# A change to a kernel

A Trainium2 kernel in raw Bass. Each change is traced through the code before it is run; then its result is given, and at the end why.

## The inputs

From the reference program:

~~~python
kernel_name = 'mk_xattn_ffn_d2_seqx_r4_46dfd6'
~~~

The reference program's inputs, by name, type and shape:

~~~text
x: float32 [2, 1024, 256]
ctx_768: float32 [2, 77, 192]
L0_xattn_Wq: float32 [256, 1024]
L0_xattn_Wk: float32 [192, 1024]
L0_xattn_Wv: float32 [192, 1024]
L0_xattn_Wo: float32 [1024, 256]
L0_xattn_bo: float32 [256]
L0_xattn_q_down: float32 [256, 32]
L0_xattn_q_up: float32 [32, 1024]
L0_xattn_q_alpha: float32 [1]
L0_xattn_k_down: float32 [192, 32]
L0_xattn_k_up: float32 [32, 1024]
L0_xattn_k_alpha: float32 [1]
L0_xattn_v_down: float32 [192, 32]
L0_xattn_v_up: float32 [32, 1024]
L0_xattn_v_alpha: float32 [1]
L0_xattn_o_down: float32 [1024, 32]
L0_xattn_o_up: float32 [32, 256]
L0_xattn_o_alpha: float32 [1]
L0_xattn_Wk_ipa: float32 [192, 1024]
L0_xattn_Wv_ipa: float32 [192, 1024]
L0_ffn_Wr1: float32 [256, 64]
L0_ffn_br1: float32 [64]
L0_ffn_Wr2: float32 [64, 8]
L0_ffn_br2: float32 [8]
L0_ffn_Ws1: float32 [256, 1024]
L0_ffn_bs1: float32 [1024]
L0_ffn_Ws2: float32 [1024, 256]
L0_ffn_bs2: float32 [256]
L0_ffn_We1: float32 [8, 256, 1024]
L0_ffn_be1: float32 [8, 1024]
L0_ffn_We2: float32 [8, 1024, 256]
L0_ffn_be2: float32 [8, 256]
L1_xattn_Wq: float32 [256, 256]
L1_xattn_bq: float32 [256]
L1_xattn_Wk: float32 [256, 192]
L1_xattn_bk: float32 [256]
L1_xattn_Wv: float32 [256, 192]
L1_xattn_bv: float32 [256]
L1_xattn_Wo: float32 [256, 256]
L1_xattn_bo: float32 [256]
L1_ffn_router_w: float32 [256, 8]
L1_ffn_w_in: float32 [8, 256, 256]
L1_ffn_b_in: float32 [8, 256]
L1_ffn_w_out: float32 [8, 256, 256]
L1_ffn_b_out: float32 [8, 256]
~~~

## The kernel

This version passes the check below. Parts that the changes do not touch are left out, as marked.

~~~python
import math
from contextlib import ExitStack
import concourse.bass as bass
from concourse import mybir
FP = mybir.dt.float32
FR = mybir.dt.float32r
I32 = mybir.dt.int32
ALU = mybir.AluOpType
ACT = mybir.ActivationFunctionType
AX = mybir.AxisListType
P = 128
NB, SEQ, D = 2, 1024, 256
TOK = NB * SEQ
NT = TOK // P
DK = D // P
KEYS, IPA, DC = 77, 4, 192
CP, CK = 96, 2
RANK = 32
E, TOPK = 8, 2
TOKEN, GATE, ROW = D, D + 1, D + 2
ST = 256
# ... lines 22 to 27 left out
LOW = 32
SPLIT = LOW + 1
class Layer:
    def __init__(self, n, heads, dh, segments, lora, hid, shared, func):
        self.n, self.heads, self.dh, self.segments = n, heads, dh, segments
        self.lora, self.hid, self.shared, self.func = lora, hid, shared, func
        self.scale = dh ** -0.5
        self.by_head = len(segments) == 1
        self.hp = P // dh
        self.groups = heads // self.hp
        self.n_g = self.hp * KEYS
        self.cols = heads * KEYS
        self.chunks = -(-self.cols // P)
# ... lines 41 to 43 left out
        self.c0 = [g * self.n_g // P for g in range(self.groups)]
# ... lines 45 to 47 left out
        self.tiles = ROUTED + self.sh_tiles
LAYERS = [
# ... lines 50 to 54 left out
class Stage:
    def __init__(self, sync, tensor, gpsimd, vector, scalar, evacuated):
        self.sync, self.tensor, self.gpsimd, self.vector, self.scalar = sync, tensor, gpsimd, vector, scalar
        self.evacuated = evacuated
# ... lines 59 to 84 left out
def wait(eng, sem, value):
    if not isinstance(value, int) or value > 0:
        eng.wait_ge(sem, value)
# ... lines 88 to 99 left out
    def load(self, sp):
        sp.dma_start(self.g.X[:], self.x.rearrange("(t p) d -> p t d", p=P)).then_inc(self.s_x, 16)
    def zero_slots(self, sp):
        rows = self.g.xs.rearrange("(a p) d -> p a d", p=P)
        sp.wait_ge(self.s_zf, 3)
        for a in range(0, rows.shape[1], 2):
            sp.dma_start(rows[:, a:a + 2, :], self.g.zero[:]).then_inc(self.g.s_zeroed, 16)
        for acc in self.g.acc[1:]:
            rows = acc[0:TOK].rearrange("(a p) d -> p a d", p=P)
            for a in range(0, NT, 2):
                sp.dma_start(rows[:, a:a + 2, :], self.g.zero[:, :, 0:D]).then_inc(self.g.s_zeroed, 16)
    def constants(self, pool):
        g, gp = self.g, self.nc.gpsimd
        gp.memset(g.ident[:], 0.0).then_inc(self.s_c, 1)
        gp.memset(g.before[:], 1.0).then_inc(self.s_c, 1)
        gp.memset(g.ones[:], 1.0).then_inc(self.s_c, 1)
        pool.wait_ge(self.s_c, 3)
        gp.affine_select(out=g.ident[:], in_=g.ident[:], compare_op=ALU.not_equal, fill=1.0,
                         base=0, pattern=[[-1, P]], channel_multiplier=1).then_inc(self.s_c, 1)
        gp.affine_select(out=g.before[:], in_=g.before[:], compare_op=ALU.is_gt, fill=0.0,
                         base=0, pattern=[[1, P]], channel_multiplier=-1).then_inc(self.s_c, 1)
        gp.iota(g.iota_e[:], pattern=[[0, NT], [1, E]], base=0, channel_multiplier=0,
                allow_small_or_imprecise_dtypes=True).then_inc(self.s_c, 1)
        gp.iota(g.iota_thr[:], pattern=[[0, E], [P, TOK // P]], base=0, channel_multiplier=0,
                allow_small_or_imprecise_dtypes=True).then_inc(self.s_c, 1)
        gp.iota(g.iota_tile[:], pattern=[[1, ROUTED], [0, E]], base=0, channel_multiplier=0,
                allow_small_or_imprecise_dtypes=True).then_inc(self.s_c, 1)
        gp.memset(g.zero[:, :, 0:D], 0.0).then_inc(self.s_zf, 1)
        gp.memset(g.zero[:, :, GATE:ROW], 0.0).then_inc(self.s_zf, 1)
        gp.iota(g.zero[:, :, TOKEN:GATE], pattern=[[0, 2], [1, 1]], base=TOK, channel_multiplier=1,
                allow_small_or_imprecise_dtypes=True).then_inc(self.s_zf, 1)
    def ones(self, dve):
        dve.wait_ge(self.s_c, 8)
        self.nc.vector.tensor_copy(self.g.ones_r[:], self.g.ones[:]).then_inc(self.s_st, 1)
    def tile_statistics(self, dve, t):
        if t == 0:
            dve.wait_ge(self.s_x, 16)
        self.nc.vector.bn_stats(self.g.stats[:, t, :], self.g.X[:, t, :]).then_inc(self.s_st, 1)
    def statistics(self, dve):
        g, v = self.g, self.nc.vector
        dve.wait_ge(self.s_st, 1 + NT)
        for t in range(NT):
            last = v.bn_aggr(g.mv[:, t, :], g.stats[:, t, :])
        last.then_inc(self.s_st, 1)
        dve.wait_ge(self.s_st, 2 + NT)
# ... lines 145 to 147 left out
        self.s_v, self.s_q, self.s_r = sem(tag + "_var_eps"), sem(tag + "_sqrt"), sem(tag + "_chain")
    def act(self, act):
        act.wait_ge(self.s_v, 1)
        self.nc.scalar.activation(self.g.sq[:], self.g.ve[:], ACT.Sqrt).then_inc(self.s_q, 1)
    def dve(self, dve):
        g, v, s_r = self.g, self.nc.vector, self.s_r
        v.tensor_scalar(g.ve[:], g.mv[:, :, 1], EPS, None, ALU.add).then_inc(self.s_v, 1)
        dve.wait_ge(self.s_q, 1)
        v.reciprocal(g.rstd[:], g.sq[:]).then_inc(s_r, 1)
        dve.wait_ge(s_r, 1)
        v.tensor_tensor(g.sq[:], g.rstd[:], g.rstd[:], ALU.mult).then_inc(s_r, 1)
        dve.wait_ge(s_r, 2)
        v.tensor_tensor(g.sq[:], g.sq[:], g.ve[:], ALU.mult).then_inc(s_r, 1)
        dve.wait_ge(s_r, 3)
        v.tensor_scalar(g.sq[:], g.sq[:], -0.5, 1.5, ALU.mult, ALU.add).then_inc(s_r, 1)
        dve.wait_ge(s_r, 4)
        v.tensor_tensor(g.rstd[:], g.rstd[:], g.sq[:], ALU.mult).then_inc(s_r, 1)
        dve.wait_ge(s_r, 5)
def first_setup(nc, ctx, own, g, L, w, sem, prepare):
    T = f"as{L.n}_"
    deviation = InverseDeviation(nc, g, sem, T + "ln")
    s_c, s_w = sem(T + "context_loaded"), [sem(f"{T}wk_wv_loaded{i}") for i in range(2)]
    s_q, s_lq = sem(T + "wq_wo_loaded"), sem(T + "low_rank_loaded")
    s_mask, s_zero, s_al = sem(T + "context_masked"), sem(T + "zeroed"), sem(T + "alpha")
    s_lk, s_low = sem(T + "ctx_lora"), sem(T + "ctx_lora_copied")
    s_ch, s_cl = sem(T + "context_high"), sem(T + "context_low")
    s_wh, s_wl = sem(T + "wk_wv_high"), sem(T + "wk_wv_low")
    s_kv, s_bh, s_bl = sem(T + "kv"), sem(T + "block_diagonal_high"), sem(T + "block_diagonal_low")
    s_u, s_us, s_uh, s_ul = sem(T + "low_rank"), sem(T + "wq_wo_sum"), sem(T + "wq_wo_high"), sem(T + "wq_wo_low")
    s_a, s_ahi, s_alo = sem(T + "a"), sem(T + "a_high"), sem(T + "a_low")
    s_b, s_bhi, s_blo = sem(T + "b"), sem(T + "b_high"), sem(T + "b_low")
    G, n, hp, dh = L.groups, L.n_g, L.hp, L.dh
    HD = L.heads * dh
    NC = 2 * CK
    JB = NB * KEYS
    org = KEYS - IPA
    with ExitStack() as staged:
        raw = [staged.enter_context(nc.sbuf_tensor(T + name, [P, NC, HD], FP)) for name in ("wk", "wv")]
        rh, rl = (staged.enter_context(nc.sbuf_tensor(T + name, [P, 1, 2, NC, P], FR)) for name in ("wh0", "wl0"))
    g.Bh[L.n], g.Bl[L.n] = (own.enter_context(nc.sbuf_tensor(f"{name}{L.n}", [P, NB, L.chunks, D], FR)) for name in ("B_high", "B_low"))
    sb = lambda name, shape, dt=FP: ctx.enter_context(nc.sbuf_tensor(T + name, shape, dt))
    pb = lambda name, shape: ctx.enter_context(nc.psum_tensor(T + name, shape, FP))
    wh, wl = (rh, sb("wh1", [P, 1, 2, NC, P], FR)), (rl, sb("wl1", [P, 1, 2, NC, P], FR))
    c, ci = sb("ctx", [CP, CK, NB, KEYS]), sb("ctx_ipa", [CP, CK, NB, KEYS])
    ch, cl = sb("ctx_high", [P, 1 + NC, JB], FR), sb("ctx_low", [P, 1 + NC, JB], FR)
    low = sb("low", [P, 2, JB])
    wq, wo, bo = sb("wq", [P, G, D]), sb("wo", [P, G, D]), sb("bo", [1, D])
    qh, ql = sb("qh", [P, 2, D], FR), sb("ql", [P, 2, D], FR)
    oh, ol = sb("oh", [P, G, D], FR), sb("ol", [P, G, D], FR)
    kd, vd = sb("kd", [CP, CK, RANK]), sb("vd", [CP, CK, RANK])
    qu, qd, od, ou = sb("qu", [RANK, HD]), sb("qd", [RANK, D]), sb("od", [RANK, HD]), sb("ou", [RANK, D])
    al, head0 = sb("al", [RANK, 4]), sb("head0", [1, P])
    kh, kl = sb("kh", [P, 2, NB, n], FR), sb("kl", [P, 2, NB, n], FR)
    vh, vl = sb("vh", [P, NB, sum(L.win)], FR), sb("vl", [P, NB, sum(L.win)], FR)
    ps_kv = pb("ps_kv", [P, 2, 2, 256])
    ps_u = pb("ps_u", [P, 2, 512])
    ps_a = pb("ps_a", [P, 2, 512])
    ps_b = pb("ps_b", [P, 2, 2, D])
    Ah, Al, Bh, Bl = g.Ah[L.n], g.Al[L.n], g.Bh[L.n], g.Bl[L.n]
    base = [sum(L.win[:gi]) for gi in range(G)]
    off = [base[gi] + gi * n - P * L.c0[gi] for gi in range(G)]
    b_items = [(b, c0, min(2, L.chunks - c0)) for b in range(NB) for c0 in range(0, L.chunks, 2)]
# ... lines 210 to 213 left out
    keys = lambda gi: slice(gi * n, (gi + 1) * n)
    def diagonal(gi, ks, vs):
        for hh in range(hp):
            rows, at = slice(dh * hh, dh * (hh + 1)), hh * KEYS
            for i, dst in enumerate((ks[rows, gi % 2, :, at:at + KEYS], vs[rows, :, at + off[gi]:at + off[gi] + KEYS])):
                yield dst, ps_kv[rows, gi % 2, i, 0:JB].rearrange("p (b j) -> p b j", b=NB)
    def sync(sp):
        for dst, src in small:
            sp.dma_start(dst[:], src).then_inc(s_c, 16)
        for i, s in enumerate(s_w):
            half = slice(i * HD // 2, (i + 1) * HD // 2)
            for dst, src in zip(raw, (w["wk"], w["wv"])):
                sp.dma_start(dst[:, :, half], src[:, :, half]).then_inc(s, 16)
            if i == 0:
                for dst, src in ranks:
                    sp.dma_start(dst[:], src).then_inc(s_lq, 16)
                for dst, src in outer:
                    sp.dma_start(dst[:], src).then_inc(s_q, 16)
        prepare.load(sp)
        prepare.zero_slots(sp)
    def tensor(pe):
        def keys_values(gi):
            pe.wait_ge(s_wl, 2 * (gi + 1))
            wait(pe, s_bl, gi - 1)
            for i in range(2):
                for k in range(NC):
                    j = k + 1 if k else i
                    last = product(nc, ps_kv[:, gi % 2, i, 0:JB], (wh[gi % 2][:, 0, i, k, :], wl[gi % 2][:, 0, i, k, :]),
                                   (ch[:, j, :], cl[:, j, :]), k == 0, k == NC - 1)
            last.then_inc(s_kv, 1)
        pe.wait_ge(s_c, 16 * len(small))
        pe.wait_ge(s_mask, 3)
        for i, down in enumerate((kd, vd)):
# ... lines 247 to 252 left out
        for gi in range(G):
# ... lines 254 to 268 left out
        for i, (b, c0, nch) in enumerate(b_items):
            wait(pe, s_blo, i - 1)
            for k in range(c0, c0 + nch):
# ... lines 272 to 275 left out
                for gi in over:
                    v0 = base[gi] + (k - L.c0[gi]) * P
# ... lines 278 to 280 left out
    def gpsimd(pool):
        gp = nc.gpsimd
        for zeros in (kh, kl, vh, vl):
            gp.memset(zeros[:].bitcast(FP), 0.0).then_inc(s_zero, 1)
        prepare.constants(pool)
        first = L.segments[0][1]
        gp.memset(head0[:, 0:first], 1.0).then_inc(s_zero, 1)
        gp.memset(head0[:, first:], 0.0).then_inc(s_zero, 1)
        for gi in range(G):
# ... lines 290 to 293 left out
    def vector(dve):
        v = nc.vector
        for zeros in (ch, cl):
# ... lines 297 to 309 left out
        for j, src in ((0, c[:, 0]), (1, c[:, 0]), (2, c[:, 1])):
# ... lines 311 to 318 left out
        v.tensor_scalar(ou[:], ou[:], al[:, 3:4], None, ALU.mult).then_inc(s_al, 1)
# ... lines 320 to 322 left out
        tiles = 0
        for gi in range(G):
            for r, dst in enumerate((wq, wo)):
                dve.wait_ge(s_u, 2 * gi + r + 1)
                v.tensor_tensor(dst[:, gi, :], dst[:, gi, :], ps_u[:, r, 0:D], ALU.add).then_inc(s_us, 1)
            for r, (src, high, dst) in enumerate(((wq, qh[:, gi % 2], ql[:, gi % 2]), (wo, oh[:, gi], ol[:, gi]))):
                dve.wait_ge(s_uh, 2 * gi + r + 1)
                v.tensor_tensor(dst, src[:, gi, :], high, ALU.subtract).then_inc(s_ul, 1)
            if gi + 1 < G:
                low_diagonal(gi + 1)
            for k in range(DK):
                dve.wait_ge(s_ahi, DK * gi + k + 1)
                v.tensor_tensor(Al[:, :, k, keys(gi)], ps_a[:, k, 0:NB * n].rearrange("p (b j) -> p b j", b=NB),
                                Ah[:, :, k, keys(gi)], ALU.subtract).then_inc(s_alo, 1)
# ... lines 337 to 343 left out
        for i, (b, k, nch) in enumerate(b_items):
            dve.wait_ge(s_bhi, i + 1)
            v.tensor_tensor(Bl[:, b, k:k + nch, :], ps_b[:, i % 2, 0:nch, :], Bh[:, b, k:k + nch, :], ALU.subtract).then_inc(s_blo, 1)
    def scalar(act):
        a = nc.scalar
        def high_w(gi):
            if gi % (G // 2) == 0:
                act.wait_ge(s_w[gi // (G // 2)], 32)
            wait(act, s_kv, gi - 1)
            for i in range(2):
                a.copy(wh[gi % 2][:, 0, i], raw[i][:, :, cols(gi)]).then_inc(s_wh, 1)
        def high_diagonal(gi):
            act.wait_ge(s_kv, gi + 1)
            wait(act, s_a, DK * (gi - 1))
            if gi == 0:
                act.wait_ge(s_zero, 6)
            for dst, src in diagonal(gi, kh, vh):
                last = a.copy(dst, src)
            last.then_inc(s_bh, 1)
        act.wait_ge(s_mask, 3)
        for j, src in ((0, c[:, 0]), (1, c[:, 0]), (2, c[:, 1])):
            a.copy(ch[0:CP, j], src.rearrange("p b j -> p (b j)"))
        a.copy(ch[0:CP, 3:], ci[:].rearrange("p k b j -> p k (b j)")).then_inc(s_ch, 1)
        act.wait_ge(s_al, 1)
        for i in range(2):
            act.wait_ge(s_lk, i + 1)
            a.activation(low[CP:P, i], ps_u[0:RANK, i, 0:JB], ACT.Copy, scale=al[:, 1 + i:2 + i]).then_inc(s_low, 1)
            act.wait_ge(s_low, i + 1)
            a.copy(ch[CP:P, i], low[CP:P, i]).then_inc(s_ch, 1)
# ... lines 373 to 375 left out
        for gi in range(G):
            for r, (src, dst) in enumerate(((wq, qh[:, gi % 2]), (wo, oh[:, gi]))):
                act.wait_ge(s_us, 2 * gi + r + 1)
                if r == 0:
                    wait(act, s_a, DK * (gi - 1))
                a.copy(dst, src[:, gi, :]).then_inc(s_uh, 1)
            if gi + 2 < G:
                high_w(gi + 2)
            if gi + 1 < G:
                high_diagonal(gi + 1)
            for k in range(DK):
                act.wait_ge(s_a, DK * gi + k + 1)
                a.copy(Ah[:, :, k, keys(gi)], ps_a[:, k, 0:NB * n].rearrange("p (b j) -> p b j", b=NB)).then_inc(s_ahi, 1)
        deviation.act(act)
        for i, (b, k, nch) in enumerate(b_items):
# ... lines 391 to 645 stand in the diff
    s_s, s_mx, s_sub, s_exp = sem(T + "scores"), sem(T + "max"), sem(T + "shifted"), sem(T + "exp")
    s_sum, s_inv, s_pn = sem(T + "sum"), sem(T + "inverse"), sem(T + "probs")
    s_pt, s_phi, s_plo = sem(T + "probs_transposed"), sem(T + "probs_high"), sem(T + "probs_low")
    s_o, s_res, s_bn, s_pad, s_aggr = sem(T + "out"), sem(T + "residual"), sem(T + "bn"), sem(T + "pad"), sem(T + "aggr")
    H, NS, CH = L.heads, len(L.segments), L.chunks
    sb = lambda name, shape, dt=FP: ctx.enter_context(nc.sbuf_tensor(T + name, shape, dt))
    pb = lambda name, shape: ctx.enter_context(nc.psum_tensor(T + name, shape, FP))
    xn = sb("xn", [P, 2, D])
    xh, xl = sb("xh", [P, 2, DK, P], FR), sb("xl", [P, 2, DK, P], FR)
    sm = sb("sm", [P, L.cols])
    pr = sb("pr", [P, 2, L.pad])
    mx, su, inv = sb("mx", [P, H, NS]), sb("su", [P, H, NS]), sb("inv", [P, H, NS])
    ph, pl = sb("ph", [P, CH, P], FR), sb("pl", [P, CH, P], FR)
    ps_x = pb("ps_x", [P, 512])
    NS2 = 2 if L.by_head else 1
    ps_s = pb("ps_s", [P, NS2, 512 * (-(-L.cols // 512))])
    ps_p = pb("ps_p", [P, 512 * (-(-L.pad // 512))])
    ps_o = pb("ps_o", [P, 512])
    NK, HB = L.banks, H // L.banks
    banked = [ps_s[:, i].rearrange("p (b x) -> p b x", b=NK)[:, :, 0:L.cols // NK] for i in range(NS2)]
    scores_of = [a.rearrange("p b (h j) -> p b h j", j=KEYS) for a in banked]
    shifted = sm[:, :].rearrange("p (b h j) -> p b h j", b=NK, j=KEYS)
    maxima = mx[:].rearrange("p (b h) s -> p b h s", b=NK)
    probs_t = ps_p[:, 0:L.pad].rearrange("p (c t) -> p c t", t=P)
    Ah, Al, Bh, Bl = g.Ah[L.n], g.Al[L.n], g.Bh[L.n], g.Bl[L.n]
    parts = (slice(0, 4), slice(4, CH))
    def steps(eng, body, cuts):
        for lo, hi in cuts:
# ... lines 674 to 676 left out
            else:
                with eng.Fori(lo, hi - 1, 2) as i:
# ... lines 679 to 841 left out
def allocate(nc, ctx, sem):
    sb = lambda name, shape, dt=FP: ctx.enter_context(nc.sbuf_tensor(name, shape, dt))
# ... lines 844 to 847 left out
    g.ident, g.before, g.ones = sb("ident", [P, P]), sb("before", [P, P]), sb("ones", [P, P])
# ... lines 849 to 851 left out
    g.zero = sb("zero", [P, 2, ROW])
    g.iota_tile = sb("iota_tile", [P, ROUTED, E])
    g.xs = nc.dram_tensor("slots_in", [SLOTS, ROW], FP, kind="Internal").ap()
    g.acc = [nc.dram_tensor(f"accumulated{a}", [TOK + P, D], FP, kind="Internal").ap() for a in range(ST // P)]
    g.Ah, g.Al, g.Bh, g.Bl = {}, {}, {}, {}
    return g
def attention_operands(nc, ctx, g, L):
    sb = lambda name, shape: ctx.enter_context(nc.sbuf_tensor(f"{name}{L.n}", shape, FR))
    g.Ah[L.n], g.Al[L.n] = sb("A_high", [P, NB, DK, L.cols]), sb("A_low", [P, NB, DK, L.cols])
    if not L.lora:
        g.Bh[L.n], g.Bl[L.n] = sb("B_high", [P, NB, L.chunks, D]), sb("B_low", [P, NB, L.chunks, D])
        g.row = sb("row", [P, NB, L.cols])
class Chain:
    def __init__(self, nc, sem, T):
        self.nc, self.sem, self.done = nc, sem(T + "chain"), 0
# ... lines 867 to 871 left out
        v, src, to, d = self.nc.vector, bufs[0], 1, 1
# ... lines 873 to 896 left out
class Dense:
    CT = 4
    def __init__(self, nc, ctx, g, L, w, sem):
        self.nc, self.g, self.L, self.w, self.sem = nc, g, L, w, sem
        T = self.T = "d_"
        sb = lambda name, shape, dt=FP: ctx.enter_context(nc.sbuf_tensor(T + name, shape, dt))
        self.NC, self.NE, self.W = NT // self.CT, E, DK * L.hid
        C = self.CT * P
# ... lines 905 to 914 left out
    def load(self, sp, e):
        q = e % 2
        wait(sp, self.s_w1l, e - 1)
        sp.dma_start(self.w1s[:, q, :], self.w["w1"][e]).then_inc(self.s_w1d[q], 16)
        wait(sp, self.s_w2l, e - 1)
        sp.dma_start(self.w2s[:, q, :], self.w["w2"][e]).then_inc(self.s_w2d[q], 16)
        wait(sp, self.s_h, self.L.m1 * self.NC * (e - 1))
        sp.dma_start(self.b1s[:, q, :], self.w["b1"][e]).then_inc(self.s_b1d[q], 16)
# ... lines 923 to 936 left out
    def prepare(self):
        nc, g, sem, T, CT, NC = self.nc, self.g, self.sem, self.T, self.CT, self.NC
        C = CT * P
        xh, xl, ex = self.xh, self.xl, self.ex
        deviation = InverseDeviation(nc, g, sem, T + "ln")
        s_w, s_rh, s_rl = sem(T + "router_loaded"), sem(T + "router_high"), sem(T + "router_low")
        s_xn, s_t = sem(T + "xn"), sem(T + "transposed")
        s_xh, s_xl = sem(T + "x_high"), sem(T + "x_low")
        s_r, s_rc, s_lg, s_mx, s_sh = (sem(T + n) for n in ("logits_t", "logits_t_copied", "logits", "max", "shifted"))
# ... lines 946 to 1034 left out
        nc, g, L, sem, T, CT, NC = self.nc, self.g, self.L, self.sem, self.T, self.CT, self.NC
# ... lines 1036 to 1038 left out
        s_m1, s_hh, s_hl, s_m2 = (sem(T + n) for n in ("first", "hidden_high", "hidden_low", "second"))
        s_h = self.s_h
        s_x, s_wt, s_out = (sem(T + n) for n in ("added", "weights", "stored"))
        chain = Chain(nc, sem, T)
        s_wtt, s_wtt_sb = sem(T + "weights_transposed"), sem(T + "weights_transposed_copied")
        s_bias, s_bias_x = sem(T + "bias"), sem(T + "bias_added")
# ... lines 1045 to 1197 left out
class Route:
    def __init__(self, nc, ctx, g, m, L, w, sem):
        self.nc, self.g, self.m, self.L, self.w, self.sem = nc, g, m, L, w, sem
        T = self.T = f"r{L.n}_"
        sb = lambda name, shape, dt=FP: ctx.enter_context(nc.sbuf_tensor(T + name, shape, dt))
# ... lines 1203 to 1205 left out
        self.is1, self.is2, self.both, self.slot = (t8(n) for n in ("is1", "is2", "both", "slot"))
# ... lines 1207 to 1212 left out
        self.up, self.down = t2("up"), t2("down")
# ... lines 1214 to 1220 left out
        self.s_w, self.s_xn, self.s_t = sem(T + "weights"), sem(T + "xn"), sem(T + "transposed")
# ... lines 1222 to 1225 left out
        self.deviation = InverseDeviation(nc, g, sem, T + "ln")
    CT, RH = 4, D // 4
    def staging(self, nc):
        T, CT, RH = self.T, self.CT, self.RH
# ... lines 1230 to 1236 left out
    def sync(self, sp):
        w = self.w
        for dst, src in ((self.r1[:], w["r1"]), (self.rb1[:], w["rb1"]), (self.r2[:], w["r2"]),
                         (self.rb2[:, 0, :], w["rb2"].to_broadcast([P, E]))):
            sp.dma_start(dst, src).then_inc(self.s_w, 16)
# ... lines 1242 to 1247 left out
        chunks = NT // CT
# ... lines 1249 to 1279 left out
        nc, chunks = self.nc, NT // self.CT
# ... lines 1281 to 1298 left out
        chunks = NT // CT
# ... lines 1300 to 1350 left out
        v, g, m, L, c = self.nc.vector, self.g, self.m, self.L, self.chain
        link, tile_e = c.link, self.tile_e
        past_p, past_s = self.ex[0:1, 0:PAIRS], self.far[0:1, 0:SINGLES]
        pairs, units, room, thr, single, up, down = self.pairs, self.units, self.room, self.thr, self.single, self.up, self.down
# ... lines 1355 to 1402 left out
def experts(nc, ctx, g, m, L, w, sem, router, idle, early):
# ... lines 1404 to 1439 left out
    S = L.sh_tiles
    ROWS = ST // P
# ... lines 1442 to 1503 left out
    def sync(sp):
        def load_w1(e, u, q):
            sp.dma_start(w1s[:, q, :], w["w1"][e].rearrange("a p n -> p (a n)")).then_inc(s_w1d[q], 16)
        def load_w2(e, u, q):
            sp.dma_start(w2s[:, q, :], w["w2"][e].rearrange("a p n -> p (a n)")).then_inc(s_w2d[q], 16)
        def step(j, q):
            static = isinstance(j, int)
            if not static or j < J:
                e = expert(sp, j, False)
                wait(sp, s_w1l, unit(j) - 1)
                load_w1(e, unit(j), 1 - q)
                wait(sp, s_xlo, j - 1)
                if static and j == S:
                    for half in m.s_sc:
                        sp.wait_ge(half, 16 * TOPK * NT // 2)
                if rows_of(j) == 1:
                    r0 = PAIRS * ST + (j - FIRST) * P
                    sp.dma_start(xin[:, q, 0, :], g.xs[r0:r0 + P, :]).then_inc(s_xl[q], 16)
                else:
                    rows = g.xs.rearrange("(j a p) d -> j p a d", p=P, a=ROWS)
                    rows = rows[j - S] if static else rows[bass.ds(j - S, 1)].rearrange("j p a d -> p (j a) d")
                    sp.dma_start(xin[:, q], rows).then_inc(s_xl[q], 16)
            if not static or S < j <= J:
                e = expert(sp, j - 1, False)
                wait(sp, s_w2l, unit(j - 1) - 1)
                load_w2(e, unit(j - 1), q)
        router.sync(sp)
        load_w1(slice(E, E + 1), 0, 0)
        load_w2(slice(E, E + 1), 0, 0)
        sp.dma_start(b1s[:], w["b1"].rearrange("e p m -> p e m")).then_inc(s_b1, 16)
        sp.dma_start(b2s[:], w["b2"].rearrange("(a e) d -> a e d", a=1).to_broadcast([P, NE, D])).then_inc(s_b2, 16)
        sp.wait_ge(router.s_eid, 1)
        step(S, S % 2)
        early.load(sp)
        steps(sp, step, S + 1, J + 1, (S + 3, FIRST - 1))
# ... lines 1539 to 1593 left out
    def scalar(act):
        def make(shared):
            def step(j, q):
# ... lines 1597 to 1603 left out
                if not static or 0 <= j < J:
# ... lines 1605 to 1608 left out
                    for mp in range(MP):
                        wait(act, s_m1, j * MP + mp + 1)
                        wait(act, s_hl, (j - 1) * MP + mp + 1)
                        for i in range(MG):
                            c = MG * mp + i
                            last = nc.scalar.activation(hf[:, c, 0:n], ps_h[:, (q * MP + mp) % 4, i, 0:n], L.func,
                                                        bias=b1s[:, e, c:c + 1])
# ... lines 1616 to 1620 left out
                if shared and not static or static and 0 <= j - 2 < S:
                    wait(act, s_sx, j - 1)
                    rows = g.acc[0][0:TOK].rearrange("(j a p) d -> j p a d", p=P, a=ROWS)
# ... lines 1624 to 1629 left out
                elif not static or j - 2 >= S:
                    wait(act, s_ev, j - 1)
                    n = j - 2 - S
                    for a in range(rows_of(j - 2)):
                        last = nc.scalar.activation(yo[:, q, a, :], yo[:, q, a, :], ACT.Copy,
                                                    scale=gate[:, n, a:a + 1] if static else gate[:, bass.ds(n, 1), a:a + 1])
# ... lines 1636 to 1653 left out
    def vector(dve):
        def make(shared):
            def step(j, q):
                static = isinstance(j, int)
                if not static or j + 1 < J:
                    if not is_shared(j + 1, shared):
# ... lines 1660 to 1662 left out
                        rows = slice(0, rows_of(j + 1))
# ... lines 1664 to 1673 left out
                if not static or 1 <= j <= J:
# ... lines 1675 to 1682 left out
                    rows = rows_of(j - 1)
# ... lines 1684 to 1713 left out
class Reload:
# ... lines 1715 to 1721 left out
    def sync(self, sp):
        for n in (ROUTED - 2, ROUTED - 1):
            sp.wait_ge(self.m.s_st[n % 2], self.m.stored(n))
        each = NT // self.PARTS
        for i, s in enumerate(self.s_x):
            ts = slice(i * each, (i + 1) * each)
            for acc, to in zip(self.g.acc, (self.g.X, self.other)):
                sp.dma_start(to[:, ts, :], acc[0:TOK].rearrange("(t p) d -> p t d", p=P)[:, ts, :]).then_inc(s, 16)
    def add(self, dve, t):
        each = NT // self.PARTS
        if t % each == 0:
            dve.wait_ge(self.s_x[t // each], 32)
        x = self.g.X[:, t, :]
        self.nc.vector.tensor_tensor(x, x, self.other[:, t, :], ALU.add).then_inc(self.s_sum, 1)
        dve.wait_ge(self.s_sum, t + 1)
        self.nc.vector.bn_stats(self.g.stats[:, t, :], x).then_inc(self.s_bn, 1)
    def statistics(self, dve):
        dve.wait_ge(self.s_bn, NT)
        for t in range(NT):
            last = self.nc.vector.bn_aggr(self.g.mv[:, t, :], self.g.stats[:, t, :])
        last.then_inc(self.s_bn, 1)
        dve.wait_ge(self.s_bn, NT + 1)
class Early:
    def __init__(self, space, w):
        HD = LAYERS[1].heads * LAYERS[1].dh
        G = LAYERS[1].groups
        shapes = {"ctx": [CP, CK, NB, KEYS], "wk": [CP, CK, HD], "wv": [CP, CK, HD], "wq": [P, G, D], "wo": [P, G, D],
                  "bo": [1, D], "bq": [P, G], "bk": [P, G], "bv": [P, G]}
        self.w, self.tiles, at = w, {}, 0
        for name, shape in shapes.items():
            n = math.prod(shape[1:])
            flat = space[0:shape[0], at:at + n]
            dims = [f"d{i}" for i in range(len(shape) - 1)]
            sizes = {d: size for d, size in zip(dims[1:], shape[2:])}
            self.tiles[name] = flat.rearrange(f"p ({' '.join(dims)}) -> p {' '.join(dims)}", **sizes)
            at += n
    def semaphores(self, sem):
        self.s_w, self.s_wk, self.s_wv, self.s_wq = (sem("early_" + n) for n in ("ctx", "wk", "wv", "wq_wo"))
    def load(self, sp):
        for names, loaded in ((("ctx",), self.s_w), (("wk", "bk"), self.s_wk), (("wv", "bv"), self.s_wv),
                              (("wq", "wo", "bo", "bq"), self.s_wq)):
            for name in names:
                sp.dma_start(self.tiles[name][:], self.w[name]).then_inc(loaded, 16)
def build(nc, t, out):
    with ExitStack() as ctx:
        handles = []
        def sem(name):
            handles.append(nc.alloc_semaphore(name=name))
            return handles[-1]
        g = allocate(nc, ctx, sem)
        part = lambda p: {k[len(p):]: a for k, a in t.items() if k.startswith(p)}
        weights = lambda L: {**part(f"a{L.n}_"), "ctx": t["ctx"]}
        def attend(own, L, prepare, before, early, after):
            with ExitStack() as setup:
# ... lines 1776 to 1782 stand in the diff
            attention_operands(nc, own, g, L0)
            run(nc, *attend(own, L0, Prepare(nc, g, t["x"], sem), None, None, None))
        m = Shared()
        sb = lambda name, shape, dt=FP: ctx.enter_context(nc.sbuf_tensor(f"m{L0.n}_{name}", shape, dt))
        m.slots, m.eid = sb("slots", [P, TOPK, NT], I32), sb("tile_expert", [1, L0.tiles + 1], I32)
        m.token, m.gate = sb("token", [P, ROUTED, ST // P], I32), sb("gate", [P, ROUTED, ST // P])
        m.space = sb("xn", [P, NT * ROW])
        m.yo = sb("yo", [P, 2, ST // P, D])
        m.xn = m.space[:].rearrange("p (t d) -> p t d", t=NT)
        early = Early(m.space, weights(L1))
        idle = [h for h in handles if h is not g.s_zeroed]
        early.semaphores(sem)
        m.s_sc = [sem(f"m{L0.n}_scattered{q}") for q in range(2)]
        with ExitStack() as mix:
            w = part(f"m{L0.n}_")
            router = Route(nc, mix, g, m, L0, w, sem)
            mixture = experts(nc, mix, g, m, L0, w, sem, router, idle, early)
        with ExitStack() as own:
            attention_operands(nc, own, g, L1)
            before = Reload(nc, own, g, m, L1, sem)
            run(nc, mixture, *attend(own, L1, None, before, early, mixture))
        for h in idle:
            nc.release_semaphore(h)
        with ExitStack() as last:
            dense = Dense(nc, last, g, L1, part(f"m{L1.n}_"), sem)
            dense.prepare()
            dense.run(out)
def host_layouts(inputs):
# ... lines 1811 to 1814 left out
    out["ctx"] = c(f["ctx_768"].transpose(2, 0, 1).reshape(CK, CP, NB, KEYS).transpose(1, 0, 2, 3))
    rows = lambda a, p: c(a.reshape(a.shape[0] // p, p, a.shape[1]).transpose(1, 0, 2))
# ... lines 1817 to 1834 left out
    def experts(p, w1, b1, w2, b2):
        n, _, hid = w1.shape
# ... lines 1837 to 1867 left out
~~~

## The check

Each version is built for the chip and then run in the instruction-level simulator with its race detector on. The run must end, and the outputs must be finite and agree with the reference within bounds. A version can fail by a data race, a semaphore race, a deadlock, NaN or inf, wrong values, a read of memory that it has not written, or a refusal by the build. The simulator fills memory that was never written with NaN and refuses most reads of bytes that still belong to an earlier tile.

## Change 1, to the kernel above

~~~diff
--- before.py
+++ after.py
@@ -391,255 +391,128 @@
             act.wait_ge(s_b, i + 1)
             a.copy(Bh[:, b, k:k + nch, :], ps_b[:, i % 2, 0:nch, :]).then_inc(s_bhi, 1)
     return Stage(sync, tensor, gpsimd, vector, scalar, (s_blo, len(b_items)))
-def attention_setup(nc, ctx, g, L, w, sem, prepare, before, early, after):
+def second_setup(nc, ctx, g, L, sem, before, early, after):
     T = f"as{L.n}_"
-    s_lq = sem(T + "low_rank_loaded")
     deviation = InverseDeviation(nc, g, sem, T + "ln")
-    s_mask = sem(T + "context_masked")
-    s_zero, s_row, s_al = sem(T + "zeroed"), sem(T + "row_zeroed"), sem(T + "alpha")
-    s_lk, s_lk_sb = sem(T + "ctx_lora"), sem(T + "ctx_lora_copied")
-    s_kv, s_bd = sem(T + "kv"), sem(T + "block_diagonal")
-    s_u, s_u_sb = sem(T + "low_rank"), sem(T + "low_rank_copied")
+    s_zk, s_zv, s_zh, s_row = sem(T + "k_zeroed"), sem(T + "v_zeroed"), sem(T + "head_mask"), sem(T + "row_zeroed")
+    s_kv, s_bk, s_bv = sem(T + "kv"), sem(T + "k_block_diagonal"), sem(T + "v_block_diagonal")
+    s_u, s_uh, s_ul = sem(T + "k_bias_row"), sem(T + "k_bias_row_high"), sem(T + "k_bias_row_low")
     s_a, s_ahi, s_alo = sem(T + "a"), sem(T + "a_high"), sem(T + "a_low")
     s_b, s_bhi, s_blo = sem(T + "b"), sem(T + "b_high"), sem(T + "b_low")
-    s_r = sem(T + "rows")
     G, n, hp, dh = L.groups, L.n_g, L.hp, L.dh
     HD = L.heads * dh
-    org = KEYS - IPA
-    KA = min(DK, 512 // n)
+    JB = NB * KEYS
     sb = lambda name, shape, dt=FP: ctx.enter_context(nc.sbuf_tensor(T + name, shape, dt))
     pb = lambda name, shape: ctx.enter_context(nc.psum_tensor(T + name, shape, FP))
-    if early:
-        c, wk, wv, wq, wo, bo, bq, bk, bv = (early.tiles[n] for n in ("ctx", "wk", "wv", "wq", "wo", "bo", "bq", "bk", "bv"))
-        s_w, s_wk, s_wv, s_wq = early.s_w, early.s_wk, early.s_wv, early.s_wq
-        n_w, n_wk, n_wv, n_wq = 1, 2, 2, 4
-    else:
-        c = sb("ctx", [CP, CK, NB, KEYS])
-        wk, wv = sb("wk", [CP, CK, HD]), sb("wv", [CP, CK, HD])
-        wq, wo = sb("wq", [P, G, D]), sb("wo", [P, G, D])
-        bo = sb("bo", [1, D])
-        s_w, s_wk, s_wv, s_wq = (sem(T + n) for n in ("context_loaded", "wk_loaded", "wv_loaded", "wq_wo_loaded"))
-        ci = sb("ctx_ipa", [CP, CK, NB, KEYS])
-        wki, wvi = sb("wki", [CP, CK, HD]), sb("wvi", [CP, CK, HD])
-        kd, vd = sb("kd", [CP, CK, RANK]), sb("vd", [CP, CK, RANK])
-        ku, vu = sb("ku", [RANK, HD]), sb("vu", [RANK, HD])
-        qu, qd = sb("qu", [RANK, HD]), sb("qd", [RANK, D])
-        od, ou = sb("od", [RANK, HD]), sb("ou", [RANK, D])
-        al = sb("al", [RANK, 4])
-        loads = [(kd, w["kd"]), (vd, w["vd"]), (al, w["alphas"].to_broadcast([RANK, 4])), (c, w["ctx"]), (ci, w["ctx"])]
-        loads_k = [(wk, w["wk"]), (ku, w["ku"]), (wki, w["wki"])]
-        loads_v = [(wv, w["wv"]), (vu, w["vu"]), (wvi, w["wvi"])]
-        loads_q = [(wq, w["wq"]), (wo, w["wo"]), (bo, w["bo"])]
-        loads_lq = [(qu, w["qu"]), (qd, w["qd"]), (od, w["od"]), (ou, w["ou"])]
-        low = sb("low", [RANK, 2, NB, KEYS])
-        n_w, n_wk, n_wv, n_wq = len(loads), len(loads_k), len(loads_v), len(loads_q)
+    c, wk, wv, wq, wo, bo, bq, bk, bv = (early.tiles[n] for n in ("ctx", "wk", "wv", "wq", "wo", "bo", "bq", "bk", "bv"))
     head0 = sb("head0", [1, P])
     kbd = sb("kbd", [P, G, NB, n])
     vbd = sb("vbd", [P, NB, sum(L.win)])
-    ps_kv = pb("ps_kv", [P, 2, 2, 256])
+    ps_kv = pb("ps_kv", [P, 2, G, 512])
     ps_u = pb("ps_u", [P, 2, 512])
     ps_a = pb("ps_a", [P, 2, 512])
-    ps_b = pb("ps_b", [P, 2, 2, D])
-    half_a = lambda i: ps_a[:, i % 2, 0:KA * n].rearrange("p (k j) -> p k j", k=KA)
+    ps_b = ps_kv[:, 0].rearrange("p q (a d) -> p q a d", d=D)
     base = [sum(L.win[:gi]) for gi in range(G)]
     off = [base[gi] + gi * n - P * L.c0[gi] for gi in range(G)]
-    a_items = [(b, k) for b in range(NB) for k in range(0, DK, KA)]
-    b_items = [(b, ch, min(2, L.chunks - ch)) for b in range(NB) for ch in range(0, L.chunks, 2)]
-    def first_head(eng):
-        keys = L.segments[0][1]
-        eng.memset(head0[:, 0:keys], 1.0).then_inc(s_zero, 1)
-        eng.memset(head0[:, keys:], 0.0).then_inc(s_zero, 1)
-    def sync(sp):
-        groups = () if early else ((loads, s_w), (loads_k, s_wk), (loads_v, s_wv), (loads_lq, s_lq), (loads_q, s_wq))
-        for group, loaded in groups:
-            for dst, src in group:
-                sp.dma_start(dst[:], src).then_inc(loaded, 16)
-        if prepare:
-            prepare.load(sp)
-        if prepare:
-            prepare.zero_slots(sp)
-        if before:
-            before.sync(sp)
-    n_u = 2
+    a_items = [(gi, b, k) for gi in range(G) for b in range(NB) for k in range(DK)]
+    b_items = [(b, c0, min(2, L.chunks - c0)) for b in range(NB) for c0 in range(0, L.chunks, 2)]
+    keys = lambda gi: slice(gi * n, (gi + 1) * n)
+    kv = lambda rows, gi, i: ps_kv[rows, i, gi, 0:JB].rearrange("p (b j) -> p b j", b=NB)
+    first = L.segments[0][1]
     def tensor(pe):
         stage_over(pe, after)
-        pe.wait_ge(s_w, 16 * n_w)
-        if L.lora:
-            pe.wait_ge(s_mask, 2)
-            for i, down in enumerate((kd, vd)):
+        pe.wait_ge(early.s_w, 16)
+        for gi in range(G):
+            for i, (weights, loaded) in enumerate(((wk, early.s_wk), (wv, early.s_wv))):
+                if gi == 0:
+                    pe.wait_ge(loaded, 32)
                 for k in range(CK):
-                    last = nc.tensor.matmul(ps_u[0:RANK, i, 0:NB * KEYS], down[:, k, :], c[:, k], start=k == 0, stop=k == CK - 1)
-                last.then_inc(s_lk, 1)
-        def keys_values(gi):
-            wait(pe, s_bd, gi - 1)
-            for i, (main, ipa, up) in enumerate(((wk, wki, ku), (wv, wvi, vu)) if L.lora else ((wk, 0, 0), (wv, 0, 0))):
-                gs = slice(gi * P, gi * P + P)
-                if gi == 0:
-                    pe.wait_ge((s_wk, s_wv)[i], 16 * (n_wk, n_wv)[i])
-                parts = [(main[:, k, gs], c[:, k]) for k in range(CK)]
-                if L.lora:
-                    parts += [(ipa[:, k, gs], ci[:, k]) for k in range(CK)]
-                    parts.append((up[:, gs], low[:, i]))
-                for lhs, rhs in parts:
-                    if rhs is parts[-1][1] and L.lora and gi == 0 and i == 0:
-                        pe.wait_ge(s_lk_sb, 2)
-                    last = nc.tensor.matmul(ps_kv[:, gi % 2, i, 0:NB * KEYS], lhs, rhs, start=rhs is parts[0][1],
-                                            stop=rhs is parts[-1][1])
+                    last = nc.tensor.matmul(ps_kv[:, i, gi, 0:JB], weights[:, k, gi * P:(gi + 1) * P], c[:, k],
+                                            start=k == 0, stop=k == CK - 1)
             last.then_inc(s_kv, 1)
-        keys_values(0)
-        keys_values(1)
-        if L.lora:
-            pe.wait_ge(s_al, 2)
-        for gi in range(G):
-            gs = slice(gi * P, gi * P + P)
-            if L.lora:
-                for r, (up, down) in enumerate(((qu, qd), (od, ou))):
-                    wait(pe, s_u_sb, gi * n_u + r - 1)
-                    nc.tensor.matmul(ps_u[:, r, 0:D], up[:, gs], down[:], start=True, stop=True).then_inc(s_u, 1)
-            if gi + 2 < G:
-                keys_values(gi + 2)
-            if gi == 0:
-                pe.wait_ge(s_wq, 16 * n_wq)
-            pe.wait_ge(s_bd, gi + 1)
-            if not L.lora:
-                for b in range(NB):
-                    wait(pe, s_u_sb, gi * n_u + b - 1)
-                    nc.tensor.matmul(ps_u[0:1, b, 0:n], bq[:, gi:gi + 1], kbd[:, gi, b, :], start=True,
-                                     stop=True).then_inc(s_u, 1)
-            else:
-                pe.wait_ge(s_u_sb, gi * n_u + 2)
-            for j, (b, k0) in enumerate(a_items):
-                a = gi * len(a_items) + j
-                wait(pe, s_alo, a - 1)
-                for k in range(k0, k0 + KA):
-                    last = nc.tensor.matmul(half_a(a)[:, k - k0, :], wq[:, gi, k * P:(k + 1) * P], kbd[:, gi, b, :],
-                                            start=True, stop=True)
-                last.then_inc(s_a, 1)
-        for i, (b, ch0, nch) in enumerate(b_items):
+        pe.wait_ge(early.s_wq, 64)
+        for a, (gi, b, k) in enumerate(a_items):
+            if (b, k) == (0, 0):
+                pe.wait_ge(s_bk, gi + 1)
+                for r in range(NB):
+                    wait(pe, s_ul, gi * NB + r - 1)
+                    nc.tensor.matmul(ps_u[0:1, r, 0:n], bq[:, gi:gi + 1], kbd[:, gi, r, :], start=True, stop=True).then_inc(s_u, 1)
+            wait(pe, s_alo, a - 1)
+            nc.tensor.matmul(ps_a[:, a % 2, 0:n], wq[:, gi, k * P:(k + 1) * P], kbd[:, gi, b, :], start=True, stop=True).then_inc(s_a, 1)
+        pe.wait_ge(s_bv, G)
+        pe.wait_ge(s_zh, 2)
+        for i, (b, c0, nch) in enumerate(b_items):
             wait(pe, s_blo, i - 1)
-            for ch in range(ch0, ch0 + nch):
+            for ch in range(c0, c0 + nch):
                 over = [gi for gi in range(G) if gi * n < (ch + 1) * P and (gi + 1) * n > ch * P]
                 for gi in over:
                     v0 = base[gi] + (ch - L.c0[gi]) * P
-                    last = nc.tensor.matmul(ps_b[:, i % 2, ch - ch0, :], vbd[:, b, v0:v0 + P], wo[:, gi, :],
+                    last = nc.tensor.matmul(ps_b[:, i % 2, ch - c0, :], vbd[:, b, v0:v0 + P], wo[:, gi, :],
                                             start=gi == over[0], stop=ch > 0 and gi == over[-1])
                 if ch == 0:
                     last = nc.tensor.matmul(ps_b[:, i % 2, 0, :], head0[:], bo[:], start=False, stop=True)
             last.then_inc(s_b, 1)
     def gpsimd(pool):
         stage_over(pool, after)
-        if prepare:
-            prepare.constants(pool)
-        if L.lora:
-            nc.gpsimd.memset(kbd[:], 0.0).then_inc(s_zero, 1)
-            first_head(nc.gpsimd)
-        if early:
-            nc.gpsimd.memset(g.row[:].bitcast(FP), 0.0).then_inc(s_row, 1)
+        gp = nc.gpsimd
+        gp.memset(g.row[:].bitcast(FP), 0.0).then_inc(s_row, 1)
+        gp.memset(head0[:, 0:first], 1.0).then_inc(s_zh, 1)
+        gp.memset(head0[:, first:], 0.0).then_inc(s_zh, 1)
     def vector(dve):
         stage_over(dve, after)
-        if not L.lora:
-            first_head(nc.vector)
-            for zeros in (kbd, vbd):
-                nc.vector.memset(zeros[:], 0.0).then_inc(s_zero, 1)
-        if L.lora:
-            dve.wait_ge(s_w, 16 * n_w)
-            nc.vector.memset(c[:, :, :, org:], 0.0).then_inc(s_mask, 1)
-            nc.vector.memset(ci[:, :, :, 0:org], 0.0).then_inc(s_mask, 1)
-            nc.vector.tensor_scalar(al[:], al[:], 1.0 / RANK, None, ALU.mult).then_inc(s_al, 1)
-            nc.vector.memset(vbd[:], 0.0).then_inc(s_zero, 1)
-            prepare.ones(dve)
-            dve.wait_ge(s_al, 1)
-            dve.wait_ge(s_lq, 16 * len(loads_lq))
-            nc.vector.tensor_scalar(qd[:], qd[:], al[:, 0:1], None, ALU.mult)
-            nc.vector.tensor_scalar(ou[:], ou[:], al[:, 3:4], None, ALU.mult).then_inc(s_al, 1)
-        dve.wait_ge(s_zero, 4)
-        def block_diagonal(gi):
+        v = nc.vector
+        v.memset(vbd[:], 0.0).then_inc(s_zv, 1)
+        dve.wait_ge(s_zv, 1)
+        dve.wait_ge(early.s_wv, 32)
+        for gi in range(G):
             dve.wait_ge(s_kv, gi + 1)
             for hh in range(hp):
-                rows = slice(dh * hh, dh * (hh + 1))
-                for i in range(2):
-                    src = ps_kv[rows, gi % 2, i, 0:NB * KEYS].rearrange("p (b j) -> p b j", b=NB)
-                    at = hh * KEYS + (off[gi] if i else 0)
-                    dst = vbd[rows, :, at:at + KEYS] if i else kbd[rows, gi, :, at:at + KEYS]
-                    if L.lora:
-                        last = nc.vector.tensor_copy(dst, src)
-                    else:
-                        last = nc.vector.tensor_scalar(dst, src, (bv if i else bk)[rows, gi:gi + 1], None, ALU.add)
-            last.then_inc(s_bd, 1)
-        added = [0]
-        def add_tile():
-            if added[0] < NT:
-                if before:
-                    before.add(dve, added[0])
-                else:
-                    prepare.tile_statistics(dve, added[0])
-                added[0] += 1
-        if not L.lora:
-            dve.wait_ge(s_wk, 16 * n_wk)
-            dve.wait_ge(s_wv, 16 * n_wv)
-        block_diagonal(0)
-        block_diagonal(1)
-        dve.wait_ge(s_wq, 16 * n_wq)
-        for gi in range(G):
-            if L.lora:
-                for r, dst in enumerate((wq, wo)):
-                    dve.wait_ge(s_u, gi * n_u + r + 1)
-                    nc.vector.tensor_tensor(dst[:, gi, :], dst[:, gi, :], ps_u[:, r, 0:D], ALU.add).then_inc(s_u_sb, 1)
-            if gi + 2 < G:
-                block_diagonal(gi + 2)
-            if not L.lora:
-                for b in range(NB):
-                    u = gi * n_u + b
-                    if u == 0:
-                        dve.wait_ge(s_row, 1)
-                    dve.wait_ge(s_u, u + 1)
-                    nc.vector.tensor_copy(g.row[0:1, b, gi * n:(gi + 1) * n], ps_u[0:1, u % 2, 0:n]).then_inc(s_r, 1)
-                    dve.wait_ge(s_r, 1 + u)
-                    nc.vector.tensor_tensor(g.row[LOW:SPLIT, b, gi * n:(gi + 1) * n], ps_u[0:1, u % 2, 0:n],
-                                            g.row[0:1, b, gi * n:(gi + 1) * n], ALU.subtract).then_inc(s_u_sb, 1)
-            for j, (b, k0) in enumerate(a_items):
-                a = gi * len(a_items) + j
-                dve.wait_ge(s_ahi, a + 1)
-                at = (slice(None), b, slice(k0, k0 + KA), slice(gi * n, (gi + 1) * n))
-                nc.vector.tensor_tensor(g.Al[L.n][at], half_a(a), g.Ah[L.n][at], ALU.subtract).then_inc(s_alo, 1)
-                for _ in range(KA):
-                    if gi > 0:
-                        add_tile()
-            if prepare and gi == G - 2:
-                prepare.statistics(dve)
-                deviation.dve(dve)
-        for i, (b, ch, nch) in enumerate(b_items):
+                rows, at = slice(dh * hh, dh * (hh + 1)), hh * KEYS + off[gi]
+                last = v.tensor_scalar(vbd[rows, :, at:at + KEYS], kv(rows, gi, 1), bv[rows, gi:gi + 1], None, ALU.add)
+            last.then_inc(s_bv, 1)
+        for a, (gi, b, k) in enumerate(a_items):
+            if (b, k) == (0, 0):
+                for r in range(NB):
+                    dve.wait_ge(s_uh, gi * NB + r + 1)
+                    v.tensor_tensor(g.row[LOW:SPLIT, r, keys(gi)], ps_u[0:1, r, 0:n], g.row[0:1, r, keys(gi)], ALU.subtract).then_inc(s_ul, 1)
+            dve.wait_ge(s_ahi, a + 1)
+            v.tensor_tensor(g.Al[L.n][:, b, k, keys(gi)], ps_a[:, a % 2, 0:n], g.Ah[L.n][:, b, k, keys(gi)], ALU.subtract).then_inc(s_alo, 1)
+        tiles = 0
+        for i, (b, c0, nch) in enumerate(b_items):
+            for _ in range(2):
+                before.add(dve, tiles)
+                tiles += 1
             dve.wait_ge(s_bhi, i + 1)
-            nc.vector.tensor_tensor(g.Bl[L.n][:, b, ch:ch + nch, :], ps_b[:, i % 2, 0:nch, :],
-                                    g.Bh[L.n][:, b, ch:ch + nch, :], ALU.subtract).then_inc(s_blo, 1)
-            for _ in range(nch):
-                add_tile()
-        while added[0] < NT:
-            add_tile()
-        if before:
-            before.statistics(dve)
-            deviation.dve(dve)
+            v.tensor_tensor(g.Bl[L.n][:, b, c0:c0 + nch, :], ps_b[:, i % 2, 0:nch, :], g.Bh[L.n][:, b, c0:c0 + nch, :], ALU.subtract).then_inc(s_blo, 1)
+        for t in range(tiles, NT):
+            before.add(dve, t)
+        before.statistics(dve)
+        deviation.dve(dve)
     def scalar(act):
         stage_over(act, after)
-        if L.lora:
-            act.wait_ge(s_al, 1)
-            for i in range(2):
-                act.wait_ge(s_lk, i + 1)
-                nc.scalar.activation(low[:, i], ps_u[0:RANK, i, 0:NB * KEYS].rearrange("p (b j) -> p b j", b=NB),
-                                     ACT.Copy, scale=al[:, 1 + i:2 + i]).then_inc(s_lk_sb, 1)
+        a_ = nc.scalar
+        a_.copy(kbd[:].rearrange("p g b j -> p (g b j)"), g.zero[:, 0, 0:1].to_broadcast([P, G * NB * n])).then_inc(s_zk, 1)
+        act.wait_ge(s_zk, 1)
+        act.wait_ge(early.s_wk, 32)
         for gi in range(G):
-            for j, (b, k0) in enumerate(a_items):
-                a = gi * len(a_items) + j
-                act.wait_ge(s_a, a + 1)
-                nc.scalar.copy(g.Ah[L.n][:, b, k0:k0 + KA, gi * n:(gi + 1) * n], half_a(a)).then_inc(s_ahi, 1)
-            if prepare and gi == G - 2:
-                deviation.act(act)
-        for i, (b, ch, nch) in enumerate(b_items):
+            act.wait_ge(s_kv, gi + 1)
+            for hh in range(hp):
+                rows, at = slice(dh * hh, dh * (hh + 1)), hh * KEYS
+                last = a_.activation(kbd[rows, gi, :, at:at + KEYS], kv(rows, gi, 0), ACT.Identity, bias=bk[rows, gi:gi + 1])
+            last.then_inc(s_bk, 1)
+        act.wait_ge(s_row, 1)
+        for a, (gi, b, k) in enumerate(a_items):
+            if (b, k) == (0, 0):
+                for r in range(NB):
+                    act.wait_ge(s_u, gi * NB + r + 1)
+                    a_.copy(g.row[0:1, r, keys(gi)], ps_u[0:1, r, 0:n]).then_inc(s_uh, 1)
+            act.wait_ge(s_a, a + 1)
+            a_.copy(g.Ah[L.n][:, b, k, keys(gi)], ps_a[:, a % 2, 0:n]).then_inc(s_ahi, 1)
+        for i, (b, c0, nch) in enumerate(b_items):
             act.wait_ge(s_b, i + 1)
-            nc.scalar.copy(g.Bh[L.n][:, b, ch:ch + nch, :], ps_b[:, i % 2, 0:nch, :]).then_inc(s_bhi, 1)
-        if before:
-            deviation.act(act)
-    return Stage(sync, tensor, gpsimd, vector, scalar, (s_blo, len(b_items)))
+            a_.copy(g.Bh[L.n][:, b, c0:c0 + nch, :], ps_b[:, i % 2, 0:nch, :]).then_inc(s_bhi, 1)
+        deviation.act(act)
+    return Stage(before.sync, tensor, gpsimd, vector, scalar, (s_blo, len(b_items)))
 def attention(nc, ctx, g, L, sem, after):
     T = f"at{L.n}_"
     s_xn, s_xt, s_xhi, s_xlo = sem(T + "xn"), sem(T + "x_transposed"), sem(T + "x_high"), sem(T + "x_low")
@@ -1776,7 +1649,7 @@
                 if L.lora:
                     first = first_setup(nc, setup, own, g, L, weights(L), sem, prepare)
                 else:
-                    first = attention_setup(nc, setup, g, L, weights(L), sem, prepare, before, early, after)
+                    first = second_setup(nc, setup, g, L, sem, before, early, after)
             return first, attention(nc, own, g, L, sem, first)
         L0, L1 = LAYERS
         with ExitStack() as own:
~~~

### Trace

1. Hunks.
- Hunk 1 replaces `attention_setup` by `second_setup`. The lora paths go. `ps_kv` grows to `[P, 2, G, 512]` and `ps_b` becomes a view of `ps_kv[:, 0]`. K evacuation, the zeroing of `kbd` and the high copy of `g.row` move from VectorE to ScalarE. The `head0` memsets move to GpSimd. `s_bd` splits into `s_bk` and `s_bv`, `s_zero` into `s_zk`, `s_zv`, `s_zh`, and `s_r`/`s_u_sb` become `s_uh`/`s_ul`. A items are one k each, without `KA`. The `before.add` calls move into the b loop. The sync body becomes `before.sync`.
- Hunk 2 changes the call for the non-lora layer.

2. PSUM space. `ps_kv` holds 2·G·512 fp32 per partition, which is 2G banks. `ps_u` and `ps_a` take 2 banks each. The total 2G + 4 fits 8 banks only for G ≤ 2. `LAYERS` is left out. The old code calls `keys_values(1)` unconditionally, so G ≥ 2. `Early` places ctx 308, wk and wv 2·HD each, wq and wo G·256 each, bo 256 and 3G values in NT·ROW = 16·258 = 4128 floats, with HD = 128·G. For G = 4 the sum is 308 + 2048 + 2048 + 256 + 12 = 4672, above 4128. For G = 3 it is 3645, which fits; G = 3 would need 10 banks. For G = 2 the total is exactly 8 banks, as in the old layout (2 + 2 + 2 + 2). The printed lines narrow G to 2 or 3; the trace continues with G = 2.

3. Bank layout. `ps_kv[rows, i, gi, 0:JB]` with JB = 154 lies in bank 2i + gi: K0 in bank 0, K1 in bank 1, V0 in bank 2, V1 in bank 3. ScalarE reads banks 0 and 1, VectorE banks 2 and 3. Can TensorE write a bank under a reader? For gi = 1 it writes banks 1 and 3 while the gi = 0 readers hold banks 0 and 2. Each bank is written once, so dropping `wait(pe, s_bd, gi - 1)` costs nothing. `last.then_inc(s_kv, 1)` sits on the final V matmul; the Trainium skill, "TensorE: Matmul & The Clock Gate", states that matmuls complete in program order, so `s_kv` ≥ gi + 1 also covers K.

4. The alias `ps_b`. Its shape is [P, G, 2, 256], and `ps_b[:, i % 2]` is bank 0 or 1, the K banks. Does a b matmul overwrite K before ScalarE has read it? TensorE passes `pe.wait_ge(s_bk, gi + 1)` at a = 0 (value 1) and a = 4 (value 2) before the b loop. The increment sits on the last of the `hp` activations, the same form as `high_diagonal` with `last.then_inc(s_bh, 1)`, and ScalarE's queue is strict FIFO per the Trainium skill, "PSUM — Partial Sum Buffer". Every b group opens with `start=gi == over[0]`, so old written-bits do not add. With nch = 2, chunk c0 is finished, bias matmul included, before chunk c0 + 1 starts in that bank. Item i = 2 waits `s_blo` ≥ 1, which follows `s_bhi` ≥ 1, so bank 0 is free of both readers.

5. `kbd`. The zero copy reads `g.zero[:, 0, 0:1]`, written by `gp.memset(g.zero[:, :, 0:D], 0.0)` in the first stage; `g.zero` lives in `allocate` for the whole kernel. That write precedes the end of the first `run`, whose body is left out. The step-0 source comes from `to_broadcast` on SBUF; the Trainium skill does not say whether ScalarE accepts it as an input, so a small build risk stays open. `act.wait_ge(s_zk, 1)` orders the zeroing before the diagonal writes. `bk` is loaded on `s_wk` together with `wk`, 2·16 = 32, and ScalarE waits for 32. `bk[rows, gi:gi + 1]` is a per-partition SBUF pointer on the same rows as input and output, a legal bias. Identity gives in + bk, the old `ALU.add`.

6. `vbd`. `dve.wait_ge(s_zv, 1)` follows the memset, `early.s_wv` ≥ 32 covers `wv` and `bv`, and `at = hh * KEYS + off[gi]` equals the old index. TensorE reads `vbd` after `pe.wait_ge(s_bv, G)` and `head0` after `pe.wait_ge(s_zh, 2)`. The two `head0` memsets cover disjoint columns.

7. `ps_u` and `g.row`. TensorE waits `s_ul` ≥ gi·2 + r − 1: none, none, 1, 2. Write (1, 0) into bank r = 0 needs the first subtraction, which read that bank after `s_uh` ≥ 1. ScalarE copies after `s_u` ≥ 1, 2, 3, 4 and after `s_row` ≥ 1. VectorE writes `g.row[LOW:SPLIT]` after `s_uh`, so it inherits the memset order. Do ScalarE and VectorE meet in one bank? ScalarE's second read of bank r needs a matmul that waited for VectorE's first read of it. The subtraction has one PSUM input and one SBUF input and is the old instruction. `bq`, `wq`, `wo`, `bo` give 64 on `s_wq`, and only TensorE reads them now, so the dropped VectorE wait on `s_wq` guarded nothing that remains.

8. `ps_a`. Items a = 0..7 run (0,0,0), (0,0,1), (0,1,0), (0,1,1), (1,0,0) … (1,1,1). `wait(pe, s_alo, a - 1)` at a = 2 needs 1, the subtraction of item 0 in the same bank; at a = 7 it needs 6, item 5. n must not exceed 512, which `ps_u[0:1, b, 0:n]` already required. Together the items write every (b, k, keys) block of `Ah` and `Al`.

9. Deadlock. At a = 4 TensorE needs `s_bk` ≥ 2, given before ScalarE's a loop, and `s_ul` ≥ 1 and 2, given by VectorE at a = 0. Its `s_alo` ≥ 3 needs `s_ahi` ≥ 3 and `s_a` ≥ 3, all earlier. VectorE's `s_uh` ≥ 3 at a = 4 needs `s_u` ≥ 3, which of the `s_ul` counts needs only `s_ul` ≥ 1. `before.add` waits on DMAs from `before.sync`, which depend on the mixture only. `deviation.act` comes last on ScalarE and waits for `s_v`, which VectorE raises after its final `s_bhi` wait. No cycle forms.

10. Tile count. The b loop adds 2 tiles per item without a bound check, so `len(b_items)` = 2·⌈chunks/2⌉ must be at most 8. With cols = heads·77, 4 heads give 3 chunks and 4 items, 8 heads give 5 chunks and 6 items, so tiles reaches 8 or 12. `range(tiles, NT)` finishes the rest, and `s_bn` reaches 16 as `statistics` expects. Only 16 heads would overrun; `probs_t` would then need 3 banks and `ps_s` 3 or more, with `ps_x` and `ps_o` making 8, or 11 under `by_head`.

11. Stage edges. All four compute bodies keep `stage_over(…, after)`; the old sync body had none and reduced to `before.sync`. The next stage waits on `(s_blo, len(b_items))`. That value follows all TensorE work, every ScalarE copy and all VectorE PSUM reads. Work after it (remaining adds, statistics, deviation) also followed it in the old code and touches no PSUM.

12. Weighing. No certain fault appears in the printed lines. The open points are the value of G (3 would be refused for PSUM space) and the broadcast source on ScalarE, both build matters. The riskiest new access is the b matmul into the K banks through `ps_b`, closed by `pe.wait_ge(s_bk, gi + 1)` reaching 2 at a = 4. The version is expected to pass.

Verdict before the run: it passes the check (chance of passing: 72 in 100).

### Result

The version passed the check. It also gave the right result on a Trainium2 chip.

## Why change 1 passed

A near version failed with a data race:

~~~text
PsumBankConflict: PSUM bank conflict (core 0): DVE READ(as1_ps_kv) and the earlier Activation READ(as1_ps_kv) both use PSUM bank 0, partitions 0-31, and nothing orders them: the earlier instruction is Activation instruction #650 and engine DVE is only synchronized with Activation instructions through #646.
Prior Instruction I-8777 : ACT Activation wait:S[as1_kv]>=1 out=[dt.float32@as1_kbd_set:[[1232, 32], [308, 2], [1, 77]]] in=[dt.float32@as1_ps_kv_set:[[1024, 32], [1, 154]], dt.float32@m0_xn_set+2614:[[4128, 32], [1, 1]], 1, 0] func=ActivationFunctionType.Identity 
[cut]
~~~

From that version to this one:

~~~diff
--- before.py
+++ after.py
@@ -409,8 +409,8 @@
     kbd = sb("kbd", [P, G, NB, n])
     vbd = sb("vbd", [P, NB, sum(L.win)])
-    ps_kv = pb("ps_kv", [P, 2, 2, 256])
+    ps_kv = pb("ps_kv", [P, 2, G, 512])
     ps_u = pb("ps_u", [P, 2, 512])
     ps_a = pb("ps_a", [P, 2, 512])
-    ps_b = pb("ps_b", [P, 2, 2, D])
+    ps_b = ps_kv[:, 0].rearrange("p q (a d) -> p q a d", d=D)
     base = [sum(L.win[:gi]) for gi in range(G)]
     off = [base[gi] + gi * n - P * L.c0[gi] for gi in range(G)]
@@ -418,5 +418,5 @@
     b_items = [(b, c0, min(2, L.chunks - c0)) for b in range(NB) for c0 in range(0, L.chunks, 2)]
     keys = lambda gi: slice(gi * n, (gi + 1) * n)
-    kv = lambda rows, gi, i: ps_kv[rows, gi % 2, i, 0:JB].rearrange("p (b j) -> p b j", b=NB)
+    kv = lambda rows, gi, i: ps_kv[rows, i, gi, 0:JB].rearrange("p (b j) -> p b j", b=NB)
     first = L.segments[0][1]
     def tensor(pe):
@@ -428,5 +428,5 @@
                     pe.wait_ge(loaded, 32)
                 for k in range(CK):
-                    last = nc.tensor.matmul(ps_kv[:, gi % 2, i, 0:JB], weights[:, k, gi * P:(gi + 1) * P], c[:, k],
+                    last = nc.tensor.matmul(ps_kv[:, i, gi, 0:JB], weights[:, k, gi * P:(gi + 1) * P], c[:, k],
                                             start=k == 0, stop=k == CK - 1)
             last.then_inc(s_kv, 1)
~~~

The change moves the K evacuation to ScalarE and leaves the V evacuation on VectorE. Both engines start on the same `wait_ge(s_kv, gi + 1)`, and nothing orders them against each other, so they must read different banks. The rule is in the Trainium skill, "PSUM — Partial Sum Buffer": two engines on one bank × quadrant collide, reads against reads and disjoint columns included, and readers can get wrong data.

In the near version `ps_kv` is `[P, 2, 2, 256]`, indexed `[rows, gi % 2, i, 0:JB]`. K and V of one group take 256 fp32 each in one 2 KiB bank. The message names that pair: the Identity activation into `as1_kbd` and a DVE read of `as1_ps_kv`, bank 0, partitions 0-31. The kernel before the change had this layout too, and there VectorE alone read both halves in `block_diagonal`.

`ps_kv = pb("ps_kv", [P, 2, G, 512])` with `ps_kv[rows, i, gi, 0:JB]` gives each (i, gi) a whole bank: ScalarE reads the i = 0 banks, VectorE the i = 1 banks. The extra banks are recovered by aliasing `ps_b` onto `ps_kv[:, 0]`. The b matmuls overwrite K only after `pe.wait_ge(s_bk, gi + 1)` has passed for the last group.

The trace in hindsight. Step 3 decided it: ScalarE and VectorE read different banks of `ps_kv`; step 4 closed the alias.

Step 2 holds: G = 3 would need 10 banks, and the sums 4672 and 3645 recount correctly. It rested on the left-out `LAYERS` and assumed G = 2. The pass settles this, since 2G + 4 ≤ 8 banks. Steps 5, 10 and 11 rested on left-out lines (`run`, head count, `stage_over`). The result settles that the broadcast source on ScalarE builds and gives right values, and that the tile count stays within NT.

To carry over. When the evacuation of one PSUM tensor is split between ScalarE and VectorE behind the same semaphore, compute the bank of each engine's slice: disjoint columns of one bank × quadrant still collide, even for two reads. Where banks are recovered by an alias, find the wait that puts the new matmul after the old reader.
